# A change to a kernel

A Trainium2 kernel in raw Bass. Each change is traced through the code before it is run; then its result is given, and at the end why.

## The inputs

From the reference program:

~~~python
kernel_name = 'mk_flamingo_gated_d4_seqx_r8_8a6472'
~~~

The reference program's inputs, by name, type and shape:

~~~text
x: float32 [4, 512, 128]
ctx_1024: float32 [4, 77, 128]
mask_BxSxS2_bk0: bool [4, 512, 77]
mask_Bx1x1xS2_bf1: bool [4, 1, 1, 77]
g_xattn: float32 [4]
g_ffn: float32 [4]
L0_xattn_Wq: float32 [128, 128]
L0_xattn_bq: float32 [128]
L0_xattn_Wk: float32 [128, 128]
L0_xattn_bk: float32 [128]
L0_xattn_Wv: float32 [128, 128]
L0_xattn_bv: float32 [128]
L0_xattn_Wo: float32 [128, 128]
L0_xattn_bo: float32 [128]
L0_ffn_router_w: float32 [128, 8]
L0_ffn_router_b: float32 [8]
L0_ffn_expert_w: float32 [8, 128, 128]
L0_ffn_expert_b: float32 [8, 128]
L1_xattn_Wq: float32 [128, 128]
L1_xattn_Wk: float32 [128, 128]
L1_xattn_Wv: float32 [128, 128]
L1_xattn_gq: float32 [128]
L1_xattn_bq: float32 [128]
L1_xattn_gk: float32 [128]
L1_xattn_bk: float32 [128]
L1_xattn_gv: float32 [128]
L1_xattn_bv: float32 [128]
L1_ffn_gate_w: float32 [8, 128]
L1_ffn_wg: float32 [8, 512, 128]
L1_ffn_bg: float32 [8, 512]
L1_ffn_wi: float32 [8, 512, 128]
L1_ffn_bi: float32 [8, 512]
L1_ffn_wo: float32 [8, 128, 512]
L1_ffn_bo: float32 [8, 128]
L2_xattn_Wq: float32 [128, 1024]
L2_xattn_bq: float32 [1024]
L2_xattn_Wk: float32 [128, 1024]
L2_xattn_bk: float32 [1024]
L2_xattn_Wv: float32 [128, 1024]
L2_xattn_bv: float32 [1024]
L2_xattn_Wo: float32 [1024, 128]
L2_xattn_bo: float32 [128]
L2_ffn_g1: float32 [128]
L2_ffn_Wq: float32 [128, 128]
L2_ffn_Wdkv: float32 [128, 64]
L2_ffn_Wuk: float32 [64, 128]
L2_ffn_Wuv: float32 [64, 128]
L2_ffn_Wo: float32 [128, 128]
L2_ffn_g2: float32 [128]
L2_ffn_gate_w: float32 [128, 8]
L2_ffn_w1: float32 [8, 128, 256]
L2_ffn_w2: float32 [8, 256, 128]
L3_xattn_w_q: float32 [128, 128]
L3_xattn_b_q: float32 [128]
L3_xattn_w_k: float32 [128, 128]
L3_xattn_b_k: float32 [128]
L3_xattn_w_v: float32 [128, 128]
L3_xattn_b_v: float32 [128]
L3_xattn_w_o: float32 [128, 128]
L3_xattn_b_o: float32 [128]
L3_ffn_Wp1: float32 [128, 128]
L3_ffn_bp1: float32 [128]
L3_ffn_Wp2: float32 [128, 8]
L3_ffn_bp2: float32 [8]
L3_ffn_W1: float32 [8, 128, 256]
L3_ffn_b1: float32 [8, 256]
L3_ffn_W2: float32 [8, 256, 128]
L3_ffn_b2: float32 [8, 128]
L3_ffn_Wo: float32 [128, 128]
L3_ffn_bo: float32 [128]
~~~

## The kernel

This version passes the check below. Parts that the changes do not touch are left out, as marked.

~~~python
import numpy as np
import concourse.bass as bass
from concourse import mybir
from contextlib import ExitStack
F32 = mybir.dt.float32
BF16 = mybir.dt.bfloat16
F16 = mybir.dt.float16
I32 = mybir.dt.int32
U8 = mybir.dt.uint8
ALU = mybir.AluOpType
ACT = mybir.ActivationFunctionType
AX = mybir.AxisListType
B, S, D = 4, 512, 128
KEYS = 77
H, HD = 16, 8
HD2 = 64
P = 128
TB = S // P
NT = B * TB
HK = H * KEYS
RG = 4
GK = H // RG * KEYS
CK = B * KEYS
NC = -(-HK // P)
LAST = HK - (NC - 1) * P
E = 8
# ... lines 27 to 30 left out
VE = HD + 1
HALF = 4
PIECES = 3
BANK = 512
# ... lines 35 to 49 left out
X0, F0, X1, F1, X2, MLA, MOE, X3, F3 = range(9)
KV1 = 2
ROUNDS = {X0: 1, F0: 1, X1: 2, F1: 1, X2: 1, MLA: 2, MOE: 1, X3: 1, F3: 1}
# ... lines 53 to 55 left out
ROUND0 = {s: before(ROUNDS, s, KV1) + (KV1 if s == X1 else 0) for s in range(9)}
TURN0 = {s: before(TURNED, s, 1) + (1 if s == X1 else 0) + (B - 1 if s == X0 else 0) for s in range(9)}
X_NEW = {X0: NT, F0: NT, X1: NT, F1: 2 * B, X2: NT, MLA: B, MOE: NT * E, X3: NT, F3: B}
XNEW0 = {s: 2 + sum(X_NEW[i] for i in range(s)) for s in range(10)}
# ... lines 60 to 66 stand in the diff
WARM = {MLA: 8, F3: 6}
FOLDS = 3 * H
BY_DVE = FOLDS // 3
EARLY = 3
# ... lines 71 to 76 stand in the diff
LEAD = 8
LAG = 5
RINGS = 3
HOLD = 4
# ... lines 81 to 83 left out
VROW = H * 2 * VE
VCOLS = TB * VROW + 2 * (16 - VE)
def extra(k):
    for name, every, offset, first, count in (("keys", 16, -20, 1, B), ("queries", 16, -18, 1, B), ("values", 16, -6, 0, B),
                                              ("turn", 4, -3, 0, QUADS), ("out", 8, 15, 0, UNITS),
                                              ("mix", 16, 24, 0, B), ("write", 16, 27, 0, B),
                                              ("rows", 16, 35, 0, 2), ("rows", 16, 32, 2, 3), ("rows", 16, 35, 3, B),
                                              ("route", 16, 38, 0, 2), ("route", 16, 44, 2, 3), ("route", 16, 38, 3, B)):
# ... lines 92 to 105 left out
class Tile:
    def __init__(self, g, u, k):
        self.k = k
        self.n = k if g is None else g * u + k
        self.group = k // TB if g is None else (g + k // TB if u == TB else None)
    def slot(self, m):
        return self.k % m
def skewed_loop(eng, steps, total, unroll):
# ... lines 114 to 128 left out
class Chain:
    def __init__(self, eng, sem, base=0):
        self.eng, self.sem, self.base, self.k = eng, sem, base, 0
    def link(self, ins):
        self.k += 1
# ... lines 134 to 140 stand in the diff
          ("1gw", E), ("1bo", D), ("below", P), ("lane", P), ("step", NT), ("tile", SLOTS),
          ("order", K2 * NT), ("row", 1), ("spare", SLOTS), ("again", E * NT), ("one", 1)],
# ... lines 143 to 157 left out
def build(nc, x_in, packed, w_ffn1, w_moe, w_mla, split2, w_ffn3, rope, mask1, mask3, normed1, sums1, out):
    ctx = ExitStack()
    with ctx:
        def sb(name, shape, dt=F32):
            return ctx.enter_context(nc.sbuf_tensor(name, shape, dt))
        def sem(name):
            return ctx.enter_context(nc.semaphore(name))
        W = sb("W", [P, PACKED])
        def w(name, rows=P):
            a, n = PLACE[name]
            return W[0:rows, a:a + n]
        x = sb("x", [P, NT, D])
        FT = sb("FT", [P, B * S])
# ... lines 171 to 174 left out
        KBD = sb("KBD", [P, B, HK])
        KBG = KBD[:, :, :].rearrange("p b n -> p (b n)")[:, 0:B * GK].rearrange("p (b n) -> p b n", b=B)
        VW = sb("VW", [P, B, NC, D])
        VBD = sb("VBD", [P, HK])
        att = sb("att", [P, 4, HK])
        PT = sb("PT", [P, 2, NC, P])
# ... lines 181 to 184 left out
        identb = sb("identb", [P, P], BF16)
        cmaskb = sb("cmaskb", [P, HK], BF16)
        tg = sb("tg", [P, 8])
# ... lines 188 to 191 left out
        rstd = sb("rstd", [P, NT])
        rrms = sb("rrms", [P, NT])
# ... lines 194 to 201 stand in the diff
        chosen = sb("chosen", [P, B], I32)
        r_s = PT[:, 0, 0:TB, :]
# ... lines 204 to 211 left out
        VBD_at = (VBD[:, :], att[:, 3, :])
        VBD0_at = VBD_at + (C[:, HK:2 * HK], C[:, 2 * HK:3 * HK])
        KBD_flat = KBD[:, :, :].rearrange("p b n -> p (b n)")
# ... lines 215 to 227 left out
        W1E = U[:, :].rearrange("p (e n) -> p e n", e=E)
# ... lines 229 to 235 stand in the diff
        PT_flat = PT[:, :, :, :].rearrange("p a c n -> p (a c n)")
        mask3_f = PT_flat[:, 0:CK]
# ... lines 238 to 258 left out
        src_row, dst_row, owner = (VBD[:, 704 + k * SLOTS:704 + (k + 1) * SLOTS].bitcast(I32) for k in range(3))
        W1M = U[:, 0:E * HID2].rearrange("p (e n) -> p e n", e=E)
# ... lines 261 to 267 stand in the diff
        oT_s = C[:, 2 * B * S:2 * B * S + S]
# ... lines 269 to 295 left out
        ps = ctx.enter_context(nc.psum_tensor("ps", [P, 8, BANK], F32))
# ... lines 297 to 302 left out
        s_stats, s_aggr, s_ve, s_rstd, s_xn = map(sem, ("stats_done", "aggregated", "var_eps", "rstd_done", "normed"))
        turned, turned_sb = sem("turned"), sem("turned_copied")
        x_new = sem("x_new")
# ... lines 306 to 309 left out
        q_ps, q_sb = sem("q_ps"), sem("q_sb")
        side_ps, side_sb, offset_set = sem("side_ps"), sem("side_sb"), sem("offset_set")
        rot_ps, rope_chain, roped = sem("rot_ps"), sem("rope_chain"), sem("roped")
        y_set, tables_set, scratch = sem("y_set"), sem("tables_set"), sem("scratch")
        kv_ps, kv_sb, kv_chain = sem("kv_ps"), sem("kv_sb"), sem("kv_chain")
        kbd, vbd, vw_ps, vw_sb, vw_bo = map(sem, ("kbd_done", "vbd_done", "vw_ps", "vw_sb", "vw_bo"))
        fold_ps, fold_act, fold_dve = sem("fold_ps"), sem("fold_act"), sem("fold_dve")
        ctx_sb = sem("ctx_projected")
# ... lines 318 to 323 stand in the diff
        diag_set, pv_ps, oT_sb, m_rec = map(sem, ("diag_set", "pv_ps", "oT_sb", "m_rec"))
        first_ps, k_flat, q_flat, k_chain, q_chain, k_split, q_split = map(
# ... lines 326 to 332 stand in the diff
        pol, pol_sb, sel_done, sel_chain = sem("pol"), sem("pol_sb"), sem("sel_done"), sem("sel_chain")
        h3_ps, h3_sb, r3_ps, r3_sb, o3_ps = map(sem, ("h3_ps", "h3_sb", "r3_ps", "r3_sb", "o3_ps"))
# ... lines 335 to 344 left out
        rows_in = [sem(f"rows_in{b}") for b in range(B)]
# ... lines 346 to 348 left out
        def tiles_before(s):
            return LAYER[s] * NT
        def wait(eng, sm, value):
            if isinstance(value, int) and value <= 0:
                return
            eng.wait_ge(sm, value)
# ... lines 355 to 362 left out
        def batch(t, b):
            v = t[:, bass.ds(b, 1)]
            return v.rearrange("p b n -> p (b n)") if len(v.shape) == 3 else v.rearrange("p b c n -> p (b c n)")
        def heads(a):
            return a.rearrange("p (h k) -> p h k", k=KEYS)
        def by_group(a):
            return a.rearrange("p (g h k) -> p g h k", g=RG, k=KEYS)
        def group_scores(s):
            if s == X2:
                return heads(flat[:, 0:HK])
            return ps[:, 0:RG, 0:GK].rearrange("p g (h k) -> p g h k", k=KEYS)
        def over_group_keys(a):
            return a.rearrange("p (g h) -> p g h", g=RG).unsqueeze(3).to_broadcast([P, RG, H // RG, KEYS])
        SPLIT = H - 6
        def over_keys(a):
            return a.unsqueeze(2).to_broadcast([P, H, KEYS])
# ... lines 379 to 387 left out
        def folded(u):
            h, k = fold_of(u)
# ... lines 390 to 395 stand in the diff
            return READS[name, n]
        def probabilities(n, g):
            return homes[4 * (n % 2) + g]
        def starts(eng, s):
            if s > X0:
                eng.wait_ge(x_new, XNEW0[s])
        block = ctx.enter_context(nc.Block())
        @block.sync
        def _(sp):
# ... lines 405 to 446 left out
            def stack(side, n):
                b, c = divmod(n, 4)
                sp.wait_ge((k_spilled, q_spilled)[side], 16 * (b + 1))
                for i in range(PIECES):
                    for j in range(PIECES):
# ... lines 452 to 458 stand in the diff
                if n < HOLD:
                    sp.wait_ge(rows_zero, 2 * (n + 1))
                else:
                    sp.wait_ge(kq_ps, WAYS * TB * (n - HOLD + 1))
# ... lines 463 to 467 left out
            sp.wait_ge(x_new, XNEW0[MOE])
# ... lines 469 to 476 left out
        def _(pe):
            mm = pe.matmul
            ident = w("ident")
# ... lines 480 to 515 left out
            def turn_weights(n):
                pe.wait_ge(w_ready, n + 1)
                pe.transpose(ps[:, 2, 0:P], w_all[:, :, :].rearrange("p t e -> p (t e)"), ident).then_inc(wT_ps, 1)
            def weighted_bias(n):
                pe.wait_ge(tables_set, 3)
                pe.wait_ge(wT_sb, n + 1)
                for b in range(B):
                    rows = slice(TB * E * b, TB * E * (b + 1))
                    mm(ps[:, 2 + b, :], wT_s[rows, :], bias_rows[n][rows, :], start=True, stop=True).then_inc(wb_ps, 1)
# ... lines 525 to 535 stand in the diff
            def keys_values(s, part=None):
                if s in (X0, X3):
# ... lines 538 to 540 left out
                    if part in (0, None):
                        mm(ps[:, k0, 0:CK], w(f"{l}wk"), w("ctxT"), start=True, stop=True).then_inc(kv_ps, 1)
                    if part in (1, None):
                        mm(ps[:, k0 + 1, 0:CK], w(f"{l}wv"), w("ctxT"), start=True, stop=True).then_inc(kv_ps, 1)
# ... lines 545 to 555 left out
                else:
                    pe.wait_ge(out_sb, SLOTS)
                    pe.wait_ge(wo_set, SLOTS)
                    for u in range(FOLDS):
# ... lines 560 to 564 left out
                        lhs = (w("2wqT")[rows, c * D:(c + 1) * D],
# ... lines 566 to 579 left out
            def cross(s):
                n0 = tiles_before(s)
                def score(t):
# ... lines 583 to 588 left out
                    if s == X2:
                        for c in range(3):
# ... lines 591 to 593 left out
                            if causal:
                                m = mm(flat[:, a:z], identb[:, :], cmaskb[:, a:z], start=False, stop=True)
                    else:
# ... lines 597 to 607 stand in the diff
                    if isinstance(t.n, int) and t.n == 0 and s in FOLD:
                        pe.wait_ge(vw_sb, (FOLD[s] + 1) * B + 1)
                    if s == X1 and t.n == 0:
                        pe.wait_ge(turned_sb, TURN0[X1] + 2 * B + 1)
                    for k in range(3):
                        pe.wait_ge(probsT, t.n * 3 + 3 * n0 + k + 1)
                        if s == X0 and k == 1 and 1 <= t.n <= 2 * PARTS:
                            pe.wait_ge(side_sb, side_piece(t.n - 1) + 1)
                        for c in range(4 * k, min(4 * k + 4, NC)):
                            m = P if c < NC - 1 else LAST
                            q = pe.transpose(ps[0:m, (3 if s == X2 else 4) + k, (c % 4) * P:(c % 4 + 1) * P],
                                             att[:, 2 + t.slot(2), c * P:c * P + m], ident)
                        q.then_inc(probsT_ps, 1)
# ... lines 621 to 639 stand in the diff
                        for c in range(4 * k, min(4 * k + 4, NC)):
# ... lines 641 to 643 left out
                    q.then_inc(attn_out, 1)
                if s != X2:
# ... lines 646 to 660 stand in the diff
                x0 = XNEW0[MOE]
# ... lines 662 to 927 left out
            def score(step, way):
# ... lines 929 to 935 stand in the diff
            def score_by_key(step, j):
                n, g = divmod(step, WAYS)
# ... lines 938 to 940 left out
                wait(pe, kq_exp, t - RINGS + 1)
                rows = SIGNS + PIECES * WAYS
                mm(ps[:, 2 * (t % RINGS) + 1, 0:S - j * P], keys[0:rows, n % HOLD, g, j * P:(j + 1) * P],
                   queries[0:rows, n % HOLD, g, j * P:S], start=True, stop=True).then_inc(kq_ps, 1)
            def weigh(n, j):
# ... lines 946 to 990 left out
            def q3(b):
                turned_copied(X3, b)
                pe.wait_ge(q_sb, b + B)
                mm(ps[:, 6, :], w("3wq"), xT_at[b % 2], start=True, stop=True).then_inc(q_ps, 1)
            def rotate(b):
                pe.wait_ge(q_sb, b + B + 1)
                wait(pe, roped, b - 1)
                mm(ps[:, 7 if b == B - 1 else 4 + b % 2, :], w("rot"), FT[:, b * S:(b + 1) * S], start=True, stop=True)\
                    .then_inc(rot_ps, 1)
            pe.wait_ge(extra_read, read("route", B - 1))
# ... lines 1001 to 1020 stand in the diff
            pe.wait_ge(pol_sb, 1)
# ... lines 1022 to 1047 left out
        def _(act):
            go = act.activation
            ident = w("ident")
# ... lines 1051 to 1062 left out
            def copy_vw(b, k0):
                vw = VW[:, b, :, :].rearrange("p c n -> p (c n)")
                go(vw[:, 0:4 * D], ps[:, k0, :], ACT.Copy)
                go(vw[:, 4 * D:8 * D], ps[:, k0 + 1, :], ACT.Copy)
                go(vw[:, 8 * D:9 * D], ps[:, k0 + 2, 0:D], ACT.Copy)
# ... lines 1068 to 1074 stand in the diff
                    b_ = w(f"{LAYER[s]}b")
                    k_to, v_to = (kT_s, vT_s) if s == X0 else (k3_s, v3_s)
                    k0 = 0 if s == X0 else 2
                    act.wait_ge(*((ld["a"], 16) if s == X0 else (ld["e"], 32)))
                    if part in (0, None):
                        act.wait_ge(kv_ps, KV_PS0[s] + 1)
                        go(k_to, ps[:, k0, 0:CK], ACT.Identity, bias=b_[:, 1:2]).then_inc(kv_sb, 1)
# ... lines 1082 to 1098 left out
            def cross(s, scale):
                n0 = tiles_before(s)
                k0 = 3 if s == X2 else 4
                def stage(t):
                    act.wait_ge(scores, t.n + n0 + 1)
                    q = FT[:, bass.ds(t.n * P, P)]
                    if s == X1:
                        go(qs[:, t.slot(2), :], q, ACT.Copy, scale=HD ** -0.5).then_inc(staged, 1)
                    else:
                        go(qs[:, t.slot(2), :], q, ACT.Copy).then_inc(staged, 1)
                def exponent(t):
# ... lines 1110 to 1122 left out
                    act.wait_ge(probsT_ps, t.n * 3 + 3 * n0 + 3)
                    go(att[:, 2 + t.slot(2), :], att[:, t.slot(2), :], ACT.Exp, scale=scale).then_inc(expd, 1)
                def evacuate(t):
                    act.wait_ge(attn_out, t.n + n0 + 1)
                    for k in range(3):
                        act.wait_ge(probsT_ps, t.n * 3 + 3 * n0 + k + 7)
                        if k < 2:
                            go(PT[:, t.slot(2), 4 * k:4 * k + 4, :].rearrange("p c n -> p (c n)"), ps[:, k0 + k, :],
                               ACT.Copy).then_inc(probsT, 1)
# ... lines 1132 to 1140 stand in the diff
                        act.wait_ge(turned_sb, TURN0[X1] + 2 * B + 1)
                if s == X0:
                    return stage, evacuate, exponent
                if s == X1:
                    def stage_next(t):
                        if not isinstance(t.n, int) or t.n >= 2:
# ... lines 1147 to 1161 stand in the diff
            def copy_wT(n):
                act.wait_ge(wT_ps, n + 1)
                go(wT_s, ps[:, 2, 0:P], ACT.Copy).then_inc(wT_sb, 1)
# ... lines 1165 to 1194 left out
                def weigh(j):
                    act.wait_ge(out_ps, j + 1)
                    act.wait_ge(weight_set, j + 1)
                    if j >= SENT:
                        act.wait_ge(sent[j % SENT], 16 * (j // SENT))
                    go(result[:, j % SENT, :], ps[:, 6 + j % 2, 0:D], ACT.Copy, scale=weight[:, j % RING:j % RING + 1])\
                        .then_inc(out_sb, 1)
# ... lines 1202 to 1394 left out
            def exponent(step, j):
                n, g = divmod(step, WAYS)
                t = WAYS * step + j
                if g == 0 and j == 0:
                    wait(act, pv_ps, n - 1)
                act.wait_ge(kq_ps, t + 1)
                go(probabilities(n, g)[:, j * S:j * S + S - j * P], ps[:, 2 * (t % RINGS) + 1, 0:S - j * P], ACT.Exp)\
                    .then_inc(kq_exp, 1)
# ... lines 1403 to 1424 left out
            def turned_x3(b):
# ... lines 1426 to 1428 left out
                go(xT_at[b % 2], ps[:, 7 if b % 2 == 0 else 3, :], ACT.Copy).then_inc(turned_sb, 1)
# ... lines 1430 to 1450 stand in the diff
                turned_copy(F3, b, 0, [(FT[:, cols(b)], None, None)])
            act.wait_ge(pol, 1)
            go(hp_s[:, :], ps[:, 6, 0:B], ACT.Gelu, bias=w("bp1")).then_inc(pol_sb, 1)
            def gelu3(t):
                sl = t.slot(2)
                wait(act, r3_ps, t.n - 1)
# ... lines 1457 to 1467 left out
        def _(pool):
# ... lines 1469 to 1471 left out
            def root(n, b, var=ve, out=rstd, rounds=1):
                pool.wait_ge(s_ve, n + 1)
                at = slice(b * TB, (b + 1) * TB)
                tt(out[:, at], var[:, at], minus_half[:, :], ALU.pow).then_inc(s_rstd, rounds)
# ... lines 1476 to 1480 left out
            def roots(s, k=0):
                for b in range(B):
                    root(ROUND0[s] + k * B + b, b)
# ... lines 1484 to 1487 left out
            def cross(s):
                n0 = tiles_before(s)
                def normalize(t):
                    pool.wait_ge(recip, t.n + n0 + 1)
                    p = heads(att[:, 2 + t.slot(2), :])
                    tt(p, p, over_keys(ri[:, t.slot(2), :]), ALU.mult).then_inc(probs, 1)
                skewed_loop(pool, [(normalize, 0)], NT, TB)
# ... lines 1495 to 1651 left out
            root(ROUND0[MOE] + B - 1, B - 1)
            starts(pool, MOE)
# ... lines 1654 to 1662 stand in the diff
                                       -NEG, NEG, ALU.mult, ALU.add)
            t.then_inc(tables_set, 1)
            pool.wait_ge(kv_chain, 7)
            for b in range(B):
                t = tt(KBG[:, b, :].rearrange("p (h k) -> p h k", k=KEYS),
# ... lines 1668 to 1675 stand in the diff
            v = nc.vector
            tt, ts, stt = v.tensor_tensor, v.tensor_scalar, v.scalar_tensor_tensor
            def moments(n, src, b, rms=None, rows=P, of_rows=None):
# ... lines 1679 to 1709 left out
            def rows_of(t, b):
                return lambda i: t[:, b * TB + i, :]
# ... lines 1712 to 1743 left out
            def cross(s):
# ... lines 1745 to 1755 left out
                def largest(t):
                    if s in (X1, X2):
                        src = heads(att[:, t.slot(2), :])
                        dve.wait_ge(scores_read, t.n + (LAYER[s] - 1) * NT + 2)
                    else:
                        src = group_scores(s)
                        dve.wait_ge(scores, t.n + n0 + 3)
                        dve.wait_ge(expd, t.n + n0 + 1)
                    top = mx[:, t.slot(2), :]
                    if s not in (X1, X2):
                        top = top.rearrange("p (g h) -> p g h", g=RG)
                    v.tensor_reduce(top, src, AX.X, ALU.max, negate=s == X1).then_inc(rowmax, 1)
                def shift(t):
                    a = heads(att[:, t.slot(2), :])
                    dve.wait_ge(rowmax, t.n + n0 + 1)
                    if s == X1:
                        tt(a[:, 0:SPLIT, :], a[:, 0:SPLIT, :], over_part(mx[:, t.slot(2), 0:SPLIT]), ALU.add).then_inc(shifted, 1)
                    elif s == X2:
                        tt(a, a, over_keys(mx[:, t.slot(2), :]), ALU.subtract).then_inc(shifted, 1)
                    else:
                        tt(by_group(att[:, t.slot(2), :]), group_scores(s), over_group_keys(mx[:, t.slot(2), :]),
                           ALU.subtract).then_inc(shifted, 1)
# ... lines 1778 to 1782 left out
                def invert(t):
                    dve.wait_ge(rowsum, t.n + n0 + 1)
                    dve.wait_ge(probs, t.n + n0 + 1)
                    v.reciprocal(ri[:, t.slot(2), :], rs[:, t.slot(2), :]).then_inc(recip, 1)
                def early_moments(t):
                    if isinstance(t.n, int) and 0 <= t.n - (NT - TB) < EARLY:
                        b = t.n - (NT - TB)
                        dve.wait_ge(x_new, XNEW0[s] + (b + 1) * TB)
# ... lines 1791 to 1794 left out
                def update(t):
                    dve.wait_ge(attn_out, t.n + n0 + 3)
# ... lines 1797 to 1812 stand in the diff
                one = lambda k: G[:, 3, :, k:k + 1]
                wide_ = lambda a: a.to_broadcast([P, NT, E])
                desc = w("desc").unsqueeze(1).to_broadcast([P, NT, E])
# ... lines 1816 to 2056 left out
            v.tensor_copy(identb[:, :], w("ident")).then_inc(bf_done, 1)
# ... lines 2058 to 2164 left out
            def largest(step, way):
                n, g = divmod(step, WAYS)
                t, i = WAYS * step + way, TB - 1 - way
                if g == 0 and way == 0:
                    wait(dve, nm_split, n - 1)
                dve.wait_ge(qk_ps, t + 1)
                wait(dve, qk_max, t - 1)
                z = (i + 1) * P
                v.tensor_tensor_reduce(unused[t % 2][:, 0:z], ps[:, 2 * (t % RINGS), 0:z], visible[:, S - z:S], -1.0, -NEG,
                                       ALU.add, ALU.min, nm[:, n % 2, g, i:i + 1]).then_inc(qk_max, 1)
# ... lines 2175 to 2220 left out
            def rope3(b):
                dve.wait_ge(rot_ps, b + 1)
                roping.link(tt(rope_a, FT[:, cols(b)], cosT, ALU.mult))
                roping.link(tt(rope_b, ps[:, 7 if b == B - 1 else 4 + b % 2, :], sinT, ALU.mult))
                tt(FT[:, cols(b)], rope_a, rope_b, ALU.add).then_inc(roped, 1)
                dve.wait_ge(roped, b + 1)
            rope3(0)
# ... lines 2228 to 2234 stand in the diff
            moments_of_x(F3, EARLY)
            for b in range(B):
                normed(ROUND0[F3] + b, None, rows_of(x, b), rows_of(y, b), b)
            for b in range(B):
                yb = y[:, b * TB:(b + 1) * TB, :]
                dve.wait_ge(turned, TURN0[F3] + b + 2)
                tt(yb, yb, bo3[:, :].unsqueeze(1).to_broadcast([P, TB, D]), ALU.add).then_inc(y_set, 1)
# ... lines 2242 to 2263 left out
            def finish(t):
                dve.wait_ge(o3_ps, t.n + 1)
                xb, yb = x[:, t.n * TB:(t.n + 1) * TB, :], y[:, t.n * TB:(t.n + 1) * TB, :]
                c.link(stt(yb, ps[:, 3, :].rearrange("p (i d) -> p i d", d=D), 0.3, yb, ALU.mult, ALU.add))
                stt(xb, yb, tg[:, 7:8], xb, ALU.mult, ALU.add).then_inc(x_new, 1)
# ... lines 2269 to 2271 left out
def _rows(v, n=P):
    out = np.zeros((P, v.size), v.dtype)
    out[:n] = v
    return out
def _pad(a):
# ... lines 2277 to 2282 stand in the diff
    rot = np.zeros((P, P), f)
# ... lines 2284 to 2288 left out
    two = lambda a: a.reshape(8, P, D).transpose(1, 0, 2).reshape(P, 8 * D)
# ... lines 2290 to 2295 stand in the diff
        "ctxT": i["ctx_1024"].reshape(CK, D).T,
        "0wq": i["L0_xattn_Wq"].T, "0wk": i["L0_xattn_Wk"].T, "0wv": i["L0_xattn_Wv"].T, "0wo": i["L0_xattn_Wo"].T,
# ... lines 2298 to 2304 left out
        "1gw": i["L1_ffn_gate_w"].T, "1bo": np.tile(i["L1_ffn_bo"], (P // E, 1)),
# ... lines 2306 to 2318 left out
        "mwo": i["L2_ffn_Wo"], "mg": np.stack([i["L2_ffn_g1"], i["L2_ffn_g2"]], 1), "mgw": i["L2_ffn_gate_w"],
# ... lines 2320 to 2326 stand in the diff
    order = [n for items in GROUPS.values() for n, _ in items]
    for n in order:
        assert v[n].shape == (P, PLACE[n][1]), (n, v[n].shape)
    return np.ascontiguousarray(np.concatenate([v[n] for n in order], 1))
# ... lines 2331 to 2333 left out
    at = np.array([HD * h + r // WAYS % HD for r, h in enumerate(head_of)])
# ... lines 2335 to 2385 left out
~~~

## The check

Each version is built for the chip and then run in the instruction-level simulator with its race detector on. The run must end, and the outputs must be finite and agree with the reference within bounds. A version can fail by a data race, a semaphore race, a deadlock, NaN or inf, wrong values, a read of memory that it has not written, or a refusal by the build. The simulator fills memory that was never written with NaN and refuses most reads of bytes that still belong to an earlier tile.

## Change 1, to the kernel above

~~~diff
--- before.py
+++ after.py
@@ -60,7 +60,9 @@
 LAYER = {X0: 0, X1: 1, X2: 2, X3: 3}
 KV_PS0 = {X0: 0, X1: 2, X2: 3, X3: 3 + H}
 KV_SB0 = {X0: 0, X3: 3}
-FOLD = {X0: 0, X3: 1}
+FOLD = {X0: 0}
+NARROW = (X3,)
+BLOCKS0 = {X0: 0, X3: B}
 KEYED = {X0: 0, X1: 1, X3: 2}
 SHARES = [(h, r, min(KEYS, r + P - (h * KEYS + r) % P)) for h in range(H)
           for r in (0, P - h * KEYS % P) if r < KEYS]
@@ -71,6 +73,8 @@
 HALVES = 2 * B
 PARTS = 5
 AHEAD = 2
+REST = GK - 2 * P
+SLOTS_OF_SCORES = 3
 UNIT0 = 2
 Q1_BANK = (2, 3, 6, 7)
 UNITS, QUADS, WAYS = 2 * B, 4 * B, 4
@@ -134,7 +138,7 @@
         ins.then_inc(self.sem, 1)
         self.eng.wait_ge(self.sem, self.base + self.k)
 GROUPS = {
-    "a": [("ident", P), ("hm", H), ("hg", H // RG), ("desc", E), ("gates", 8), ("ctxT", CK),
+    "a": [("ident", P), ("hm", H), ("hg", H // RG), ("ones", 3 * 32), ("desc", E), ("gates", 8), ("ctxT", CK),
           ("0wq", D), ("0wk", D), ("0wv", D), ("0wo", D), ("0b", 3), ("0bo", D)],
     "k": [("1wq", D), ("1wkv", 2 * D), ("1gb", 4), ("1gv", 2 * D)],
     "b": [("0we", E * D), ("0eb", D), ("0rw", E), ("0rb", E),
@@ -194,8 +198,8 @@
         minus_half = sb("minus_half", [P, TB])
         offset = sb("offset", [P, NT])
         mx = sb("mx", [P, 2, H])
-        rs = sb("rs", [P, 2, H])
-        ri = sb("ri", [P, 2, H])
+        ri2 = sb("ri2", [P, 2, 2, H])
+        rs, ri = ri2[:, 0, :, :], ri2[:, 1, :, :]
         rec = sb("rec", [P, TB, RG, 2])
         w_all = sb("w_all", [P, NT, E])
         hp_s = sb("hp_s", [P, B])
@@ -229,7 +233,13 @@
         KBD_flat = KBD[:, :, :].rearrange("p b n -> p (b n)")
         VW_flat = VW[:, :, :, :].rearrange("p b c n -> p (b c n)")
         k3_s, v3_s, kA_s, kB_s = (KBD_flat[:, 3 * HK + k * CK:3 * HK + (k + 1) * CK] for k in range(4))
-        VBD3_at = VBD_at + (KBD_flat[:, HK:2 * HK], KBD_flat[:, 2 * HK:3 * HK])
+        VBG = VBD[:, :].rearrange("p (b n) -> p b n", b=B)
+        VN = VW_flat[:, 0:B * 3 * P].rearrange("p (b c n) -> p b c n", b=B, c=3)
+        ORS = VW_flat[:, 1536:1536 + 2 * BANK].rearrange("p (a n) -> p a n", a=2)
+        onT = VW_flat[:, 2560:2560 + 4 * P].rearrange("p (a n) -> p a n", a=2)
+        inverse = VW_flat[:, 3072:3072 + 4 * P].rearrange("p (a n) -> p a n", a=2)
+        PTR = VW_flat[:, 3584:3584 + 2 * BANK].rearrange("p (a n) -> p a n", a=2)
+        share = cmaskb[:, 0:P]
         xn1 = KBD_flat[:, 0:NT * ROW].rearrange("p (t d) -> p t d", d=ROW)
         kv_rows = [KBD_flat[0:KEYS, 2100 + r * TB * D:2100 + (r + 1) * TB * D].rearrange("p (t d) -> p t d", d=D)
                    for r in range(KV1)]
@@ -261,7 +271,7 @@
         W2M = U[:, E * HID2:2 * E * HID2].rearrange("p (e j d) -> p e j d", e=E, d=D)
         W3F = U[:, 4096:4096 + E * SEL].rearrange("p (e n) -> p e n", e=E)
         mneg = C[:, 0:NT * KEYS].rearrange("p (t k) -> p t k", k=KEYS)
-        rope_a, rope_b = PT[:, 0, 4:8, :].rearrange("p c n -> p (c n)"), PT[:, 1, 0:4, :].rearrange("p c n -> p (c n)")
+        rope_a, rope_b = att[:, 3, 0:S], att[:, 3, S:2 * S]
         nb3 = C[:, 0:B * HK // 2].bitcast(BF16).rearrange("p (b n) -> p b n", b=B)
         c_s = C[:, 0:B * S]
         o_s = C[:, B * S:2 * B * S].rearrange("p (t d) -> p t d", d=D)
@@ -318,6 +328,7 @@
         staged, scores, scores_read, rowmax, shifted = map(sem, ("q_staged", "scores", "scores_read", "rowmax", "shifted"))
         expd, rowsum, recip, probs, probsT_ps, probsT, attn_out = map(
             sem, ("exp_done", "rowsum", "recip", "probs", "probsT_ps", "probsT", "attn_out"))
+        n_weighed, n_sumsT, n_spread, x_biased = map(sem, ("n_weighed", "n_sumsT", "n_spread", "x_biased"))
         mla_ps, mla_sb, zeros_set, ones_set, mask_set = map(sem, ("mla_ps", "mla_sb", "zeros_set", "ones_set", "mask_set"))
         extra_ps, extra_read = sem("extra_ps"), sem("extra_read")
         qk_ps, qk_max, kq_ps, kq_exp = map(sem, ("qk_ps", "qk_max", "kq_ps", "kq_exp"))
@@ -326,7 +337,6 @@
             sem, ("first_ps", "k_flat", "q_flat", "k_chain", "q_chain", "k_split", "q_split"))
         k_spilled, q_spilled, rows_zero, nm_chain, nm_split, neg_set = map(
             sem, ("k_spilled", "q_spilled", "rows_zero", "nm_chain", "nm_split", "neg_set"))
-        stacked = [sem(f"stacked{r}") for r in range(HOLD)]
         e0_ps, e0_scaled, e0_added, e0_pair, e0_half, e0_chain = map(
             sem, ("e0_ps", "e0_scaled", "e0_added", "e0_pair", "e0_half", "e0_chain"))
         up_ps, silu, gated, down_ps = map(sem, ("up_ps", "silu", "gated", "down_ps"))
@@ -390,6 +400,14 @@
             return (KBD[:, :, :], C[:, :].rearrange("p (b n) -> p b n", b=B), VWT)[k][:, :, h * KEYS:(h + 1) * KEYS]
         def attended(s, t):
             return ps[:, 6 + t.slot(2), 0:D] if s == X2 else ps[:, 7, t.slot(2) * D:(t.slot(2) + 1) * D]
+        def tail_bank(q):
+            return 6 + q % 2
+        def sums_by_query(q):
+            return ps[:, 0, GK + q % 2 * 2 * H:GK + q % 2 * 2 * H + 2 * H]
+        def pair_at(bank):
+            return ps[:, bank:bank + 2, BANK - P:BANK]
+        def rows_of_group(g):
+            return slice(32 * g, 32 * g + 32)
         def put(name, n):
             return NTH[name, n] + 1
         def read(name, n):
@@ -452,7 +470,7 @@
                         at = HD * (PIECES * i + j)
                         src = split2[side, b, (i, j)[side], 32 * c:32 * c + 32, :].rearrange("(d g) n -> d g n", g=WAYS)
                         sp.dma_start((keys, queries)[side][at:at + HD, n % HOLD, :, :], src)\
-                            .then_inc(stacked[n % HOLD], 16)
+                            .then_inc(rows_in[n % HOLD], 16)
             spill(1, 0)
             spill(0, 0)
             for n in range(QUADS):
@@ -525,11 +543,11 @@
             def fold_values(s, wo, b):
                 n = FOLD[s] * B + b
                 pe.wait_ge(vbd, n + 1)
-                pe.wait_ge(vw_sb, n + (3 if s == X0 else 1))
+                pe.wait_ge(vw_sb, n + 3)
                 for c in range(NC):
                     m = P if c < NC - 1 else LAST
                     to = ps[0:m, fold_bank(s, b) + c // 4, (c % 4) * D:(c % 4 + 1) * D]
-                    t = mm(to, (VBD_at if s == X0 else VBD3_at)[b][:, c * P:c * P + m], wo, start=True, stop=c > 0)
+                    t = mm(to, VBD_at[b][:, c * P:c * P + m], wo, start=True, stop=c > 0)
                     if c == 0:
                         t = mm(to, ident, w(f"{LAYER[s]}bo"), start=False, stop=True)
                 t.then_inc(vw_ps, 1)
@@ -597,11 +615,7 @@
                         for g in range(RG):
                             rows = slice(32 * g, 32 * g + 32)
                             m = mm(ps[:, g, 0:GK], qs[rows, t.slot(2), :], batch(KBG, t.group)[rows, :],
-                                   start=True, stop=s != X3)
-                        if s == X3:
-                            for g in range(RG):
-                                m = mm(ps[:, g, 0:GK], identb[:, :], batch(nb3, t.group)[:, g * GK:(g + 1) * GK],
-                                       start=False, stop=True)
+                                   start=True, stop=True)
                     m.then_inc(scores, 1)
                 def turn_probs(t):
                     pe.wait_ge(probs, t.n + n0 + 3)
@@ -621,19 +635,11 @@
                 def late_fold(t):
                     if s == X1 and t.n + 2 < B:
                         turn_q1(t.n + 2)
-                    if s == X3 and t.n == 0:
-                        rotate(B - 1)
-                        pe.wait_ge(roped, B - 1)
-                        pe.wait_ge(q_sb, 2 * B)
-                    if s == X3 and t.n + 2 < B:
-                        fold_values(s, w(f"{LAYER[s]}wo"), t.n + 2)
                 def product(t):
                     if s == X0 and t.n in (0, 2 * TB, 3 * TB):
                         pe.wait_ge(side_sb, side_piece(PARTS * (t.n // TB - 1) - 1) + 1 if t.n else side_query(3) + 1)
                     if s == X1 and t.n == 0:
                         pe.wait_ge(values_in, 16 * len(SHARES))
-                    if s == X3 and t.n == 0:
-                        pe.wait_ge(roped, B)
                     pe.wait_ge(x_new, t.n + XNEW0[s] - (1 if s == X2 else 0))
                     for k in range(3):
                         pe.wait_ge(probsT, t.n * 3 + 3 * n0 + k + 4)
@@ -646,15 +652,96 @@
                     pe.wait_ge(kbd, KEYED[s] + 1)
                 if s == X2:
                     pe.wait_ge(vw_bo, 1)
-                elif s == X3:
-                    pe.wait_ge(vw_sb, FOLD[s] * B + 3)
-                if s == X2:
                     pe.wait_ge(bf_done, 2)
-                if s == X3:
-                    pe.wait_ge(tables_set, 4)
                 if s == X0:
                     return score, product, turn_probs
                 skewed_loop(pe, [(score, 0), (late_fold, 0), (product, 3), (turn_probs, 2)], NT, TB if s == X2 else NT)
+            def value_blocks(s, b):
+                pe.wait_ge(vbd, BLOCKS0[s] + B)
+                if b == 3:
+                    pe.wait_ge(vw_sb, BLOCKS0[s] + 2)
+                bank = b % 3
+                for c in range(2):
+                    pe.transpose(ps[:, bank, c * P:(c + 1) * P], VBG[:, b, c * P:(c + 1) * P], ident)
+                pe.transpose(ps[0:REST, bank, 2 * P:3 * P], VBG[:, b, 2 * P:GK], ident).then_inc(vw_ps, 1)
+            def narrow(s):
+                n0, m0 = tiles_before(s), NT * NARROW.index(s)
+                def score(t):
+                    b = t // TB
+                    if t % TB == 0:
+                        pe.wait_ge(roped, b + 1)
+                    wait(pe, shifted, n0 + t + 1)
+                    for g in range(RG):
+                        rows = rows_of_group(g)
+                        mm(ps[:, g, 0:GK], FT[rows, t * P:(t + 1) * P], KBG[rows, b, :], start=True, stop=False)
+                    for g in range(RG):
+                        rows = rows_of_group(g)
+                        m = mm(ps[:, g, 0:GK], share[rows, :], nb3[rows, b, g * GK:(g + 1) * GK], start=False, stop=True)
+                    m.then_inc(scores, 1)
+                def turn_piece(t, k):
+                    p = 3 * (n0 + t) + k
+                    if k == 0:
+                        pe.wait_ge(expd, n0 + t + 3)
+                    wait(pe, probsT, p + 2)
+                    e = att[:, t % SLOTS_OF_SCORES, :]
+                    if k < 2:
+                        for i in range(4):
+                            at = (2 * k + i // 2) * GK + i % 2 * P
+                            q = pe.transpose(ps[:, 4 + p % 2, i * P:(i + 1) * P], e[:, at:at + P], ident)
+                    else:
+                        for g in range(RG):
+                            q = pe.transpose(ps[0:REST, 4 + p % 2, g * P:(g + 1) * P], e[:, g * GK + 2 * P:(g + 1) * GK], ident)
+                    q.then_inc(probsT_ps, 1)
+                def weigh(t):
+                    q, i = divmod(t, 2)
+                    if t == 0:
+                        pe.wait_ge(vw_sb, BLOCKS0[s] + B + 1)
+                    for a in range(2):
+                        for c in range(3):
+                            pe.wait_ge(probsT, 3 * (n0 + t) + (5 if c < 2 else 6))
+                            for g in range(RG):
+                                m = P if c < 2 else REST
+                                lhs = VN[0:m, t // TB, c, rows_of_group(g)] if a == 0 else w("ones")[0:m, 32 * c:32 * c + 32]
+                                z = mm(ps[rows_of_group(g), tail_bank(q), (2 * a + i) * P:(2 * a + i + 1) * P], lhs,
+                                       PT[:, t % 2, 2 * g + c, :] if c < 2 else PTR[0:REST, t % 2, g * P:(g + 1) * P],
+                                       start=c == 0, stop=c == 2)
+                    z.then_inc(n_weighed, 1)
+                def turn_sums(q):
+                    pe.wait_ge(rowsum, n0 + 2 * q + 2)
+                    for i in range(2):
+                        z = mm(sums_by_query(q)[:, i * H:(i + 1) * H], ORS[:, q % 2, (2 + i) * P:(3 + i) * P],
+                               ident.rearrange("p (h d) -> p h d", d=HD)[:, :, 0], start=True, stop=True)
+                    z.then_inc(n_sumsT, 1)
+                def turn_inverse(q):
+                    pe.wait_ge(staged, n0 + 2 * q + 2)
+                    for i in range(2):
+                        z = pe.transpose(pair_at(2)[:, i, :], inverse[:, q % 2, i * P:(i + 1) * P], ident)
+                    z.then_inc(n_spread, 1)
+                def project(q):
+                    pe.wait_ge(probs, n0 + 2 * q + 4)
+                    for i in range(2):
+                        z = mm(pair_at(0)[:, i, :], onT[:, q % 2, i * P:(i + 1) * P], w(f"{LAYER[s]}wo"), start=True, stop=True)
+                    z.then_inc(attn_out, 2)
+                pe.wait_ge(kbd, KEYED[s] + 1)
+                pe.wait_ge(tables_set, 5)
+                for k in range(NT + 5):
+                    if k < NT:
+                        score(k)
+                    if k == 0:
+                        rotate(B - 1)
+                    if k >= 5 and k % 2 == 1:
+                        turn_inverse((k - 5) // 2)
+                    if 0 <= k - 2 < NT:
+                        weigh(k - 2)
+                    if 0 <= k - 1 < NT:
+                        turn_piece(k - 1, 0)
+                        turn_piece(k - 1, 1)
+                    if k >= 6 and k % 2 == 0:
+                        project((k - 6) // 2)
+                    if k >= 3 and k % 2 == 1 and (k - 3) // 2 < NT // 2:
+                        turn_sums((k - 3) // 2)
+                    if 0 <= k - 1 < NT:
+                        turn_piece(k - 1, 2)
             def experts():
                 units = E * J2
                 per = E * TB
@@ -929,7 +1016,7 @@
                 n, g = divmod(step, WAYS)
                 t, i = WAYS * step + way, TB - 1 - way
                 if g == 0 and way == 0:
-                    pe.wait_ge(stacked[n % HOLD], 16 * 2 * PIECES * PIECES * (n // HOLD + 1))
+                    pe.wait_ge(rows_in[n % HOLD], 48 + 16 * 2 * PIECES * PIECES * (n // HOLD + 1))
                 wait(pe, qk_max, t - RINGS + 1)
                 mm(ps[:, 2 * (t % RINGS), 0:(i + 1) * P], queries[0:STACK, n % HOLD, g, i * P:(i + 1) * P],
                    keys[0:STACK, n % HOLD, g, 0:(i + 1) * P], start=True, stop=True).then_inc(qk_ps, 1)
@@ -1001,20 +1088,20 @@
             turn_x3(0)
             turn_x3(1)
             q3(0)
-            pe.wait_ge(kv_chain, 5)
-            fold_values(X3, w("3wo"), 0)
+            for b in range(3):
+                value_blocks(X3, b)
             starts(pe, X3)
             rotate(0)
             q3(1)
             turn_x3(2)
             rotate(1)
-            fold_values(X3, w("3wo"), 1)
+            value_blocks(X3, 3)
             q3(2)
             turn_x3(3)
             rotate(2)
             q3(3)
             pe.wait_ge(turned_sb, TURN0[X3] + B + 1)
-            cross(X3)
+            narrow(X3)
             prepare(F3, None)
             pe.wait_ge(turned_sb, TURN0[F3] + B + 1)
             mm(ps[:, 6, 0:B], w("wp1"), FT[:, S - 1:B * S:S], start=True, stop=True).then_inc(pol, 1)
@@ -1068,7 +1155,7 @@
                 return go(vw[0:LAST, 9 * D:10 * D], ps[0:LAST, k0 + 2, D:2 * D], ACT.Copy)
             def fold_values(s, b):
                 n = b + FOLD[s] * B
-                act.wait_ge(vw_ps, n + (5 if s == X0 else 3))
+                act.wait_ge(vw_ps, n + 5)
                 copy_vw(b, fold_bank(s, b)).then_inc(vw_sb, 1)
             def keys_values(s, part=None):
                 if s in (X0, X3):
@@ -1132,9 +1219,6 @@
                         else:
                             go(PT[:, t.slot(2), 8, :], ps[:, k0 + 2, 0:P], ACT.Copy)
                             go(PT[0:LAST, t.slot(2), 9, :], ps[0:LAST, k0 + 2, P:2 * P], ACT.Copy).then_inc(probsT, 1)
-                def late_fold(t):
-                    if s == X3 and isinstance(t.n, int) and t.n + 2 < B:
-                        fold_values(s, t.n + 2)
                 def last_queries(t):
                     if isinstance(t.n, int) and t.n == 1:
                         queries1(B - 1)
@@ -1147,15 +1231,40 @@
                             stage(t)
                     steps = [(stage_next, -1), (evacuate, 3), (exponent, 1), (last_queries, 0)]
                     return stage, lambda: skewed_loop(act, steps, NT, TB)
-                def stage_last(t):
-                    if isinstance(t.n, int) and t.n == TB - 1:
-                        act.wait_ge(roped, B)
-                    if not isinstance(t.n, int) or t.n >= 2:
-                        stage(t)
-                if s == X3:
-                    steps = [(stage_last, -1), (evacuate, 3), (exponent, 1), (late_fold, 0)]
-                    return stage, lambda: skewed_loop(act, steps, NT, TB)
                 skewed_loop(act, [(stage, 0), (evacuate, 3), (exponent, 1)], NT, TB)
+            def value_blocks(s, b):
+                act.wait_ge(vw_ps, BLOCKS0[s] + b + 3)
+                go(VN[:, b, 0:2, :].rearrange("p c n -> p (c n)"), ps[:, b % 3, 0:2 * P], ACT.Copy)
+                go(VN[0:REST, b, 2, :], ps[0:REST, b % 3, 2 * P:3 * P], ACT.Copy).then_inc(vw_sb, 1)
+            def narrow(s, scale):
+                n0, m0 = tiles_before(s), NT * NARROW.index(s)
+                def exponent(t):
+                    act.wait_ge(shifted, n0 + t + 2)
+                    e = att[:, t % SLOTS_OF_SCORES, :]
+                    go(e, e, ACT.Exp, scale=scale).then_inc(expd, 1)
+                def take_sums(q):
+                    act.wait_ge(n_weighed, m0 + 2 * q + 2)
+                    if q >= 2:
+                        act.wait_ge(probs, n0 + 2 * q)
+                    go(ORS[:, q % 2, :], ps[:, tail_bank(q), :], ACT.Copy).then_inc(rowsum, 2)
+                def evacuate(t, k):
+                    p = 3 * (n0 + t) + k
+                    if t >= 2:
+                        act.wait_ge(n_weighed, m0 + t - 1)
+                    act.wait_ge(probsT_ps, p + 7)
+                    if k < 2:
+                        go(PT[:, t % 2, 4 * k:4 * k + 4, :].rearrange("p c n -> p (c n)"), ps[:, 4 + p % 2, :], ACT.Copy)\
+                            .then_inc(probsT, 1)
+                    else:
+                        go(PTR[0:REST, t % 2, :], ps[0:REST, 4 + p % 2, :], ACT.Copy).then_inc(probsT, 1)
+                for k in range(1, NT + 3):
+                    if k - 1 < NT:
+                        exponent(k - 1)
+                    if k >= 3 and k % 2 == 1:
+                        take_sums((k - 3) // 2)
+                    if k - 1 < NT:
+                        for piece in range(3):
+                            evacuate(k - 1, piece)
             def gate_exp(n, chain, src, dst):
                 act.wait_ge(gate_chain, chain)
                 go(dst, src, ACT.Exp).then_inc(exp_gate, 1)
@@ -1430,21 +1539,18 @@
             def queries3(b):
                 act.wait_ge(q_ps, 2 * B + b + 1)
                 go(FT[:, cols(b)], ps[:, 6, :], ACT.Identity, bias=w("3b")[:, 0:1]).then_inc(q_sb, 1)
-            stage3, last_cross = cross(X3, HD ** -0.5)
             turned_x3(0)
             turned_x3(1)
             queries3(0)
-            fold_values(X3, 0)
+            for b in range(3):
+                value_blocks(X3, b)
             queries3(1)
             turned_x3(2)
-            fold_values(X3, 1)
+            value_blocks(X3, 3)
             queries3(2)
-            act.wait_ge(roped, 1)
-            stage3(Tile(None, TB, 0))
             turned_x3(3)
             queries3(3)
-            stage3(Tile(None, TB, 1))
-            last_cross()
+            narrow(X3, HD ** -0.5)
             starts(act, F3)
             go(hp_s[:, :], w("gates")[:, 0:B], ACT.Gelu)
             for b in range(B):
@@ -1654,9 +1760,12 @@
             pool.wait_ge(w_ready, 4)
             pool.wait_ge(kv_sb, KV_SB0[X3] + 2)
             for b in range(B):
-                tt(heads(VBD3_at[b]), v3_s[:, b * KEYS:(b + 1) * KEYS].unsqueeze(1).to_broadcast([P, H, KEYS]),
-                   over_keys(w("hm")), ALU.mult).then_inc(vbd, 1)
+                tt(VBG[:, b, :].rearrange("p (h k) -> p h k", k=KEYS),
+                   v3_s[:, b * KEYS:(b + 1) * KEYS].unsqueeze(1).to_broadcast([P, H // RG, KEYS]),
+                   w("hg").unsqueeze(2).to_broadcast([P, H // RG, KEYS]), ALU.mult).then_inc(vbd, 1)
+            pool.memset(share, 1.0 / 32).then_inc(tables_set, 1)
             pool.wait_ge(ld["e"], 32)
+            pool.tensor_scalar(w("3bo"), w("3bo"), tg[:, 3:4], None, ALU.mult).then_inc(x_biased, 1)
             for b in range(B):
                 t = pool.tensor_scalar(heads(nb3[:, b, :]),
                                        mask3_u8[:, b * KEYS:(b + 1) * KEYS].unsqueeze(1).to_broadcast([P, H, KEYS]),
@@ -1668,8 +1777,22 @@
                        k3_s[:, b * KEYS:(b + 1) * KEYS].unsqueeze(1).to_broadcast([P, H // RG, KEYS]),
                        w("hg").unsqueeze(2).to_broadcast([P, H // RG, KEYS]), ALU.mult)
             t.then_inc(kbd, 1)
-            roots(X3)
-            cross(X3)
+            def spread_inverse(s):
+                for q in range(NT // 2):
+                    pool.wait_ge(recip, tiles_before(s) + 2 * q + 2)
+                    pool.tensor_copy(inverse[:, q % 2, :].rearrange("p (i h d) -> p i h d", i=2, d=HD),
+                                     ri2[:, q % 2, :, :].unsqueeze(3).to_broadcast([P, 2, H, HD])).then_inc(staged, 2)
+            def add_bias(s, b):
+                pool.wait_ge(s_xn, TB * (ROUND0[s] + b + 1))
+                pool.wait_ge(x_biased, 1)
+                xb = x[:, b * TB:(b + 1) * TB, :]
+                tt(xb, xb, w(f"{LAYER[s]}bo").unsqueeze(1).to_broadcast([P, TB, D]), ALU.add).then_inc(x_biased, 1)
+            for b in range(B):
+                root(ROUND0[X3] + b, b)
+                if b >= 1:
+                    add_bias(X3, b - 1)
+            add_bias(X3, B - 1)
+            spread_inverse(X3)
             roots(F3)
         @block.vector
         def _(dve):
@@ -1797,16 +1920,54 @@
                     xt = x[:, bass.ds(t.n, 1), :].rearrange("p t d -> p (t d)")
                     stt(xt, attended(s, t), tg[:, LAYER[s]:LAYER[s] + 1], xt, ALU.mult, ALU.add)\
                         .then_inc(x_new, 1)
-                def last_rope(t):
-                    if s == X3 and isinstance(t.n, int) and t.n == 0:
-                        rope3(B - 1)
                 if s == X1:
                     steps = [(add_to_scores, 0), (largest, 0), (total, 1), (invert, 1), (shift, 0)]
                 elif s == X2:
                     steps = [(add_to_scores, 0), (total, 1), (largest, 0), (invert, 1), (shift, 0)]
                 else:
                     steps = [(largest, 0), (shift, 0), (total, 1), (invert, 1)]
-                skewed_loop(dve, steps + [(last_rope, 0), (update, 3), (early_moments, 3)], NT, TB)
+                skewed_loop(dve, steps + [(update, 3), (early_moments, 3)], NT, TB)
+            def narrow(s):
+                n0, m0 = tiles_before(s), NT * NARROW.index(s)
+                def largest(t):
+                    dve.wait_ge(scores, n0 + t + 3)
+                    v.tensor_reduce(mx[:, t % 2, :].rearrange("p (g h) -> p g h", g=RG), group_scores(s), AX.X, ALU.max)\
+                        .then_inc(rowmax, 1)
+                def shift(t):
+                    dve.wait_ge(rowmax, n0 + t + 1)
+                    if t >= SLOTS_OF_SCORES:
+                        dve.wait_ge(probsT_ps, 3 * (n0 + t - SLOTS_OF_SCORES + 1) + 6)
+                    tt(by_group(att[:, t % SLOTS_OF_SCORES, :]), group_scores(s), over_group_keys(mx[:, t % 2, :]),
+                       ALU.subtract).then_inc(shifted, 1)
+                def invert(q):
+                    dve.wait_ge(n_sumsT, m0 // 2 + q + 1)
+                    v.reciprocal(ri2[:, q % 2, :, :].rearrange("p i h -> p (i h)"), sums_by_query(q)).then_inc(recip, 2)
+                def scale(q):
+                    dve.wait_ge(n_spread, m0 // 2 + q + 1)
+                    tt(onT[:, q % 2, :].rearrange("p (i n) -> p i n", i=2), pair_at(2),
+                       ORS[:, q % 2, 0:2 * P].rearrange("p (i n) -> p i n", i=2), ALU.mult).then_inc(probs, 2)
+                def update(q):
+                    dve.wait_ge(attn_out, n0 + 2 * q + 4)
+                    if q % 2 == 0:
+                        dve.wait_ge(x_biased, q // 2 + 2)
+                    xt = x[:, 2 * q:2 * q + 2, :]
+                    stt(xt, pair_at(0), tg[:, LAYER[s]:LAYER[s] + 1], xt, ALU.mult, ALU.add).then_inc(x_new, 2)
+                for k in range(NT + 6):
+                    if k >= 7 and k % 2 == 1:
+                        update((k - 7) // 2)
+                    if k >= 6 and k % 2 == 0 and (k - 6) // 2 < NT // 2:
+                        scale((k - 6) // 2)
+                    if k >= 4 and k % 2 == 0 and (k - 4) // 2 < NT // 2:
+                        invert((k - 4) // 2)
+                    if k < NT:
+                        largest(k)
+                        shift(k)
+                    if k == 0:
+                        rope3(B - 1)
+                    if 0 <= k - NT < EARLY:
+                        b = k - NT
+                        dve.wait_ge(x_new, XNEW0[s] + (b + 1) * TB)
+                        moments(ROUND0[s + 1] + b, rows_of(x, b), b)
             def gate(s, n, base, tanh):
                 c = Chain(dve, gate_chain, base)
                 g = lambda k: G[:, k, :, :]
@@ -2228,7 +2389,7 @@
             normed_x3(B - 1)
             rope3(1)
             rope3(2)
-            cross(X3)
+            narrow(X3)
             starts(dve, F3)
             ts(bo3[:, :], w("3fbo"), 0.3, None, ALU.mult).then_inc(y_set, 1)
             dve.wait_ge(y_set, 1)
@@ -2277,6 +2438,12 @@
     out = np.zeros((P, a.shape[1]), a.dtype)
     out[:a.shape[0]] = a
     return out
+def _same_head(first, row, n=P):
+    out = np.zeros((P, 32), np.float32)
+    for r in range(n):
+        h = (first + r) // KEYS
+        out[row + r, h * HD:(h + 1) * HD] = 1.0
+    return out
 def _pack(i):
     f = np.float32
     ident = np.eye(P, dtype=f)
@@ -2290,6 +2457,7 @@
     v = {
         "ident": ident,
         "hg": (np.arange(P)[:, None] // HD % (H // RG) == np.arange(H // RG)[None, :]).astype(f),
+        "ones": np.concatenate([_same_head(0, 0), _same_head(P, 0), _same_head(2 * P, 0, REST)], 1),
         "hm": (np.arange(P)[:, None] // HD == np.arange(H)[None, :]).astype(f),
         "desc": np.tile(np.arange(E, 0, -1, dtype=f), (P, 1)),
         "gates": _rows(np.concatenate([i["g_xattn"], i["g_ffn"]])),
@@ -2320,7 +2488,7 @@
         "mcm": diag,
         "3wq": i["L3_xattn_w_q"], "3wk": i["L3_xattn_w_k"], "3wv": i["L3_xattn_w_v"], "3wo": i["L3_xattn_w_o"],
         "3b": np.stack([i["L3_xattn_b_q"], i["L3_xattn_b_k"], i["L3_xattn_b_v"]], 1),
-        "3bo": _rows(i["L3_xattn_b_o"], KEYS), "rot": rot,
+        "3bo": _rows(i["L3_xattn_b_o"]), "rot": rot,
         "wp1": i["L3_ffn_Wp1"], "bp1": i["L3_ffn_bp1"][:, None], "wp2": i["L3_ffn_Wp2"], "bp2": _rows(i["L3_ffn_bp2"]),
         "3fwo": i["L3_ffn_Wo"], "3fbo": _rows(i["L3_ffn_bo"]),
     }
~~~

### Trace

1. Hunks in order.
- Constants: `FOLD` loses X3; `NARROW`, `BLOCKS0`, `REST` = 308-256 = 52 and three score slots appear.
- Pack: "ones" is added and "3bo" goes to all rows.
- SBUF: `rs`/`ri` become views of `ri2`. `VBG` lies on VBD. `VN`, `ORS`, `onT`, `inverse` and `PTR` lie on `VW_flat`. `share` lies on `cmaskb`, and `rope_a`/`rope_b` move to `att[:,3]`.
- Semaphores: four are new, and `stacked` becomes `rows_in` with an offset of 48.
- PSUM helpers: `tail_bank` is bank 6/7, `sums_by_query` is bank 0 columns 308..371, and `pair_at(0|2)` is columns 384..511 of banks 0,1 or 2,3.
- PE, Act, Pool and DVE: `cross(X3)` becomes `value_blocks` plus `narrow`; Pool scales `3bo`, adds bias to x and spreads inverses.

2. Semaphore bases, read from code that passes. `largest` waits `scores` t+n0+3, so that base is 2. `probs`, `attn_out` and `expd` are also base 2, `probsT` is 3 and `probsT_ps` is 6. `rowsum` and `recip` are 0. Score t raises `scores` to 48+t+3, which the new `largest` waits for. The new `exponent` waits `shifted` n0+t+2, so a base of 1 is assumed; then `score` waiting n0+t+1 means shift t-1 is done.

3. Are the `vw_sb` constants off? The old X3 fold b waited b+5 and the last wait was 9, so the count before X3 is 5. The new b=3 waits 4+2 = 6, block 0 copied, which frees bank 0. `weigh(0)` waits 9, all four copied. Act waits `vw_ps` 7+b, and the old value was the same. `vbd` 8 is all four Pool products. These counts agree.

4. Value layout. `VBG[:,b]` is 128 by 308; its transposes are 128, 128 and 52 rows, giving `VN[key, b, c, d]`. `turn_piece(t,k)` for k<2 puts group 2k+i//2, block i%2 into PT index 4k+i = 2g+c, which is what `weigh` reads. Piece 2 lands in `PTR` at g*P. "ones" marks head (first+r)//77 in eight columns. The ident slice with step 8 takes row 8h, giving 16 sums. Spreading 1/sum over eight columns and transposing matches the ORS rows. Values are right.

5. Accumulation in `weigh`: the loop is a, c, g. For quadrant g the c=0 start is followed by c=1 and c=2 before a=1 starts there, so by the PSUM page of the Trainium skill no open group loses its bits. The score group in bank g starts, then the bias adds; nothing else starts in that bank between, since the second g loop follows directly. The bias is 32 rows of 1/32, exact in bf16, if mask rows are equal across partitions; the loading line is not printed.

6. Deadlock check.
- k=3: PE does score(3), weigh(1), pieces of tile 2, `turn_sums(0)`. Act at k=3 does exponent(2), `take_sums(0)`, which waits `n_weighed` 2, met by weigh(1).
- k=4: DVE invert(0) waits `n_sumsT` 1, from PE k=3.
- k=5: `turn_inverse(0)` waits `staged` 50, after Pool.
- k=6: DVE scale(0), then PE project(0).
- k=7: update(0).
- The last trips: PE k=20 does project(7), DVE k=21 does update(7). Early moments at k=18 need x_new +12, given by update(5) at k=17. It ends.

7. Buffer reuse. `ORS` q waits probs 48+2q, scale q-2 done. `att` slot t%3 waits the transposes of t-3. PT t waits weigh t-2. `ri2[q%2]` is rewritten after scale(q-1), which implies the spread of q-1. `project(q+1)` waits scale(q+1), which follows update(q). These close by bytes.

8. Bias and masks. `x_biased` goes to 1, then 2 to 5; update(2b) waits b+2. `tables_set` 5 is the old 4 plus `share`. Whether `s_xn` counts TB per round, and whether `rows_in` stood at 48 with its waits over, rests on left-out lines. The removed `kv_chain` 5 wait on PE also has its partner hidden; `value_blocks` at least waits on `vbd`.

9. Do the new PSUM tails share banks with an access by another engine that runs at the same time? PE at k=6: `score(6)` writes banks 0..3, then `project(0)` waits `probs` 52 and writes columns 384..511 of banks 0 and 1. DVE at k=6: scale(0) raises `probs` to 52, then `largest(6)` reads `group_scores`, banks 0..3. After scale(0) both are ready once scores(6) is there. Project waits for nothing later on DVE, and largest waits only `scores` 57, which precedes project. The PE write and the DVE read of banks 0 and 1 are unordered.

10. The other pairs. At k=7, update(0) waits `attn_out` 52, from PE k=6, and reads banks 0,1. `score(7)` waits only shift(6), which stands before update(0) on DVE. At k=5, `turn_inverse(0)` writes banks 2,3 after score(5), while DVE runs largest(5) on them. At k=4, invert(0) reads bank 0 and score(4), waiting only for `roped` and shift(3), writes it. All cover the same 32-partition quadrants.

11. Does disjointness of columns save this? The PSUM page says a different address in the same bank and quadrant still collides, with `PSUM_COLLISION` and wrong reads. The kernel's own older counts fit that: `product` for X0/X1 has both slots in bank 7 and waits `x_new` t+XNEW0, update t-1 done. X2, with banks 6 and 7, waits one less. The new `narrow` has no such wait. No line in PE or DVE `narrow` closes the pairs of steps 9 and 10.

12. Weighing. Dataflow, counts and byte reuse hold as far as printed. The fault is the sharing of banks 0..3 between score tiles and tails, with PE and DVE unordered from k=4 on; the first pair is invert(0) against score(4). The ranking below it: the hidden `rows_in` offset and the dropped `kv_chain` wait, only possible. The forecast is a PSUM bank conflict reported as a data race, with some doubt because the sharing looks deliberate.

Verdict before the run: it fails with a data race (chance of passing: 42 in 100).

### Result

The version failed with a data race.

~~~text
PsumBankConflict: PSUM bank conflict (core 0): PE WRITE(ps) and the earlier DVE READ(ps) both use PSUM bank 0, partitions 0-31, and nothing orders them: the earlier instruction is DVE instruction #1932 and engine PE is only synchronized with DVE instructions through #1930.
Prior Instruction I-14968 : DVE TensorTensor wait:S[probsT_ps]>=153 out=[dt.float32@att_set:[[4928, 128], [1, 1232]]] in=[dt.float32@ps_set:[[4096, 128], [512, 4], [1, 308]], dt.float32@mx_set+16:[[32, 128], [1, 16], [0, 77]]] op=AluOpType.subtract  update:S[shifted]++1
Current Instruction I-5953 :  PE Matmult wait:S[rowsum]>=50 out=[dt.float32@ps_set+308:[[4096, 128], [1, 16]]] in=[dt.float32@W_set:[[9626, 128], [8, 16]], dt.float32@VW_set+1792:[[5120, 128], [1, 128]]] start_tensor_calc=True stop_tensor_calc=True tile_size=(128, 128) tile_position=(0, 0) 
~~~

## Trying a fix

Steps 9 to 11 found this sharing of banks 0 to 3. The message names an earlier pair: PE `turn_sums(0)`, `rowsum` 50, against DVE `shift(3)`, `probsT_ps` 153. `score(3)` waits only for `shift(2)`. A repair can order tail writes after `shift(k)`, and scores after tail reads.

~~~diff
--- before.py
+++ after.py
@@ -726,8 +726,14 @@
                 pe.wait_ge(tables_set, 5)
                 for k in range(NT + 5):
+                    if k >= 4 and k % 2 == 0:
+                        pe.wait_ge(recip, n0 + min(k - 2, NT))
+                    if k >= 7 and k % 2 == 1:
+                        pe.wait_ge(x_new, XNEW0[s] + k - 5)
                     if k < NT:
                         score(k)
                     if k == 0:
                         rotate(B - 1)
+                    if 3 <= k < NT:
+                        pe.wait_ge(shifted, n0 + k + 2)
                     if k >= 5 and k % 2 == 1:
                         turn_inverse((k - 5) // 2)
~~~

The `shifted` wait puts every tail write after `shift(k)`. On even trips `recip` covers `scale` and `invert` before the next score; on odd trips `x_new` covers `update`. The same waits cover the trips past NT, where `turn_sums(7)` would meet `update(5)` and `project(5)` would meet `invert(6)`. Each awaited DVE step needs only PE work of earlier trips or `score(k)`, so no deadlock is expected. Values and the likely safe left-out handovers into and out of `narrow` remain the risk. Chance of passing: 82 in 100.

The patched version passed the check.

The pass confirms that the added waits order the reported pair and the other bank sharings. Past NT, `recip` holds trip 16 until `invert(6)`, which follows `shift(15)`. The patch cures the fault, though no chip ran it. It gives up overlap of scores with tail reads. Standing ahead of `weigh`, and also on trip 4, which writes no tail into banks 0 to 3, the `shifted` wait orders more than needed. No wait was tested alone.

## Why change 1 failed

The deciding rule is on the Trainium skill's PSUM page: it goes by bank and quadrant, so disjoint columns do not help. Before the change, X3's `attended` results lay in bank 7 and its scores in banks 0 to 3, so no tail met a score there. A chip would be harmed if the two overlap: the page measured mostly wrong reads for TensorE writes against VectorE reads.

The trace in hindsight. Steps 9 to 11 decided it: score banks shared with the tails, no order between PE and DVE, collision by bank. They name real unordered pairs, but not the reported one.

Step 12 is false in "unordered from k=4 on; the first pair is invert(0) against score(4)": the reported pair lies at k = 3. Step 6 had listed `turn_sums(0)` among the work of that trip, but steps 9 to 12 never set it against the reads of the score banks.

Step 8 rested on left-out lines for `s_xn`, `rows_in` and `kv_chain`, and step 2 assumed the `shifted` base of 1, which fits the message's gap. The patched version keeps the `rows_in` offset and also lacks the `kv_chain` wait, so neither fails the simulator's check.

To carry over. When small results are moved into spare columns of a PSUM bank that another engine reads or writes, list every writer and reader of that bank from the first trip on, and find what orders each cross-engine pair that shares a 32-partition quadrant of it; disjoint columns give no protection.
